# A change to a kernel

A Trainium2 kernel in raw Bass. Each change is traced through the code before it is run; then its result is given, and at the end why.

## The inputs

From the reference program:

~~~python
kernel_name = 'mk_dlrm_tower_d1_rec_r8_e3bb91'
~~~

The reference program's inputs, by name, type and shape:

~~~text
r_bottom_output: float32 [2048, 128]
ids: int32 [2048, 26]
tbl_0: float32 [125000, 128]
tbl_1: float32 [12500, 128]
tbl_2: float32 [12500, 128]
tbl_3: float32 [1000, 128]
tbl_4: float32 [1000, 128]
tbl_5: float32 [12500, 128]
tbl_6: float32 [1250, 128]
tbl_7: float32 [12500, 128]
tbl_8: float32 [12500, 128]
tbl_9: float32 [1000, 128]
tbl_10: float32 [1250, 128]
tbl_11: float32 [12500, 128]
tbl_12: float32 [12500, 128]
tbl_13: float32 [1000, 128]
tbl_14: float32 [1000, 128]
tbl_15: float32 [12500, 128]
tbl_16: float32 [1250, 128]
tbl_17: float32 [1000, 128]
tbl_18: float32 [1250, 128]
tbl_19: float32 [12500, 128]
tbl_20: float32 [1000, 128]
tbl_21: float32 [1000, 128]
tbl_22: float32 [1000, 128]
tbl_23: float32 [1000, 128]
tbl_24: float32 [1000, 128]
tbl_25: float32 [1000, 128]
W_top1: float32 [479, 512]
b_top1: float32 [512]
W_top2: float32 [512, 256]
b_top2: float32 [256]
W_top3: float32 [256, 1]
~~~

## The kernel

This version passes the check below. Lines that stand in the diff are not repeated here, as marked.

~~~python
from contextlib import ExitStack
import concourse.bass as bass
from concourse import mybir
P = 128
D = 128
# ... lines 6 to 32 stand in the diff
        def psum(name, shape):
            return ctx.enter_context(nc.psum_tensor(name, shape, F32))
# ... lines 35 to 47 stand in the diff
        w1_lo = sb("w1_lo", [P, K1, HIDDEN1], F32R)
        w2_hi = sb("w2_hi", [P, M1, HIDDEN2], F32R)
        w2_lo = sb("w2_lo", [P, M1, HIDDEN2], F32R)
        b1_sb = sb("b1_sb", [P, M1])
# ... lines 52 to 117 stand in the diff
        def _(pool):
            pool.memset(identity[:], 0.0).then_inc(identity_zero, 1)
            pool.wait_ge(identity_zero, 1)
            pool.affine_select(out=identity[:], in_=identity[:], compare_op=ALU.not_equal, fill=1.0,
                               base=0, pattern=[[-1, P]], channel_multiplier=1).then_inc(identity_ready, 1)
            with pool.Fori(0, BLOCKS) as b:
                for q in range(BLOCK_TILES):
# ... lines 125 to 310 stand in the diff
    from concourse.bass_utils import run_bass_kernel_spmd
    a = {name: np.asarray(v) for name, v in inputs.items()}
    at, pairs = layer1_rows()
    w1 = np.zeros((P, K1, HIDDEN1), np.float32)
    w1[:, :PAIR_TILES][at >= 0] = a["W_top1"][at[at >= 0]]
# ... lines 316 to 322 stand in the diff
        "in_b2": a["b_top2"].reshape(M2, P).T,
        "in_w3": a["W_top3"].reshape(M2, P).T,
    }
    for f in range(TABLES):
        arrays[f"in_tbl_{f}"] = a[f"tbl_{f}"]
    arrays = {name: np.ascontiguousarray(x) for name, x in arrays.items()}
    nc = bacc.Bacc("TRN2", target_bir_lowering=False, num_devices=1)
# ... lines 330 to 336 stand in the diff
    return r.results[0]["out"]
~~~

## The check

Each version is built for the chip and then run in the instruction-level simulator with its race detector on. The run must end, and the outputs must be finite and agree with the reference within bounds. A version can fail by a data race, a semaphore race, a deadlock, NaN or inf, wrong values, a read of memory that it has not written, or a refusal by the build. The simulator fills memory that was never written with NaN and refuses most reads of bytes that still belong to an earlier tile.

## Change 1, to the kernel above

~~~diff
--- before.py
+++ after.py
@@ -6,27 +6,43 @@
 BATCH = 2048
 TABLES = 26
 SLOTS = TABLES + 1
+PITCH = 32
 BLOCK_TILES = 4
 BLOCKS = BATCH // (P * BLOCK_TILES)
 TILES = BLOCKS * BLOCK_TILES
 BLOCK = P * BLOCK_TILES
 HIDDEN1, HIDDEN2 = 512, 256
 M1, M2 = HIDDEN1 // P, HIDDEN2 // P
+ONEHOT = [3, 4, 9, 13, 14, 17, 20, 21]
+ONEHOT_ROWS = 1000
+CHUNKS = 8
+ROW_PARTS = ONEHOT_ROWS // CHUNKS
+NH = len(ONEHOT)
+GATHERED = [f for f in range(TABLES) if f not in ONEHOT]
+NG = len(GATHERED)
+SLOT_TABLES = GATHERED + ONEHOT
 GROUP = 4
-GROUPS = -(-TABLES // GROUP)
+GROUPS = -(-NG // GROUP)
+SIZES = [min(GROUP, NG - GROUP * g) for g in range(GROUPS)]
+BLOCK_GROUPS = BLOCK_TILES * GROUPS
 RING = 2
-SIZES = [min(GROUP, TABLES - GROUP * g) for g in range(GROUPS)]
 QUADRANT = 32
-COLUMNS = [7, 7, 6, 6]
-COLUMNS_FROM = [1, 8, 15, 21]
-PAIR_TILES = max(COLUMNS)
+HALVES = 2 * BLOCK_TILES
+HALF_QUADS = P // 8
+GRAM_COLUMNS = SLOTS - 1
+COLUMNS_FROM = [15, 19, 23, 11]
+PAIR_TILES = 4
+COLUMN_ROWS = [c + PAIR_TILES - 1 for c in COLUMNS_FROM]
+ASIDE = 10
+FREE_ROW = QUADRANT * 3 + COLUMN_ROWS[3]
+ASIDE_AT = [[10, 8], [9, 7, 2], [6, 5, 4, 3], [1]]
 K1 = PAIR_TILES + 1
 F32 = mybir.dt.float32
 F32R = mybir.dt.float32r
 I32 = mybir.dt.int32
 ALU = mybir.AluOpType
 ACT = mybir.ActivationFunctionType
-def dlrm_tower(nc, xT, ids, tables, w1, b1, w2, b2, w3, out):
+def dlrm_tower(nc, xT, ids, onehot_ids, row_numbers, gathered, onehot_tables, w1, b1, w2, b2, w3, out):
     with ExitStack() as ctx:
         def sb(name, shape, dt=F32):
             return ctx.enter_context(nc.sbuf_tensor(name, shape, dt))
@@ -35,13 +51,19 @@
         def sem(name):
             return ctx.enter_context(nc.semaphore(name))
         identity = sb("identity", [P, P])
-        index = [sb(f"index{h}", [P, 2 * TABLES], I32) for h in range(2)]
-        rows = sb("rows", [P, RING, TABLES, D])
-        features = sb("features", [P, BLOCK_TILES, P, SLOTS])
+        index = [sb(f"index{h}", [P, 2 * NG], I32) for h in range(2)]
+        rows = sb("rows", [P, RING, NG, D])
+        features = sb("features", [P, BLOCK_TILES, P, PITCH])
         bottom = sb("bottom", [P, BATCH])
         bottom_hi = sb("bottom_hi", [P, BLOCK], F32R)
         bottom_lo = sb("bottom_lo", [P, BLOCK], F32R)
+        row_number = sb("row_number", [P, CHUNKS])
+        table_raw = sb("table_raw", [P, CHUNKS, D])
+        table_hi = sb("table_hi", [P, 2, CHUNKS, D], F32R)
+        table_lo = sb("table_lo", [P, 2, CHUNKS, D], F32R)
+        wanted = sb("wanted", [P, 2, BLOCK], I32)
         pairs = sb("pairs", [P, 2, PAIR_TILES, P])
+        aside = sb("aside", [P, 2, ASIDE, P])
         pairs_hi = sb("pairs_hi", [P, PAIR_TILES, BLOCK], F32R)
         pairs_lo = sb("pairs_lo", [P, PAIR_TILES, BLOCK], F32R)
         w1_hi = sb("w1_hi", [P, K1, HIDDEN1], F32R)
@@ -52,66 +74,134 @@
         b2_sb = sb("b2_sb", [P, M2])
         w3_sb = sb("w3_sb", [P, M2])
         h1 = sb("h1", [P, 2, BLOCK])
-        h1_hi = sb("h1_hi", [P, M1, BLOCK], F32R)
-        h1_lo = sb("h1_lo", [P, M1, BLOCK], F32R)
         h2 = sb("h2", [P, M2, BLOCK])
         y_sb = sb("y_sb", [P, TILES])
-        late = features[:, 2:4].rearrange("p q b s -> p (q b s)")
-        w1_raw = late[:, 0:K1 * HIDDEN1].rearrange("p (k n) -> p k n", k=K1)
-        w2_raw = late[:, K1 * HIDDEN1:K1 * HIDDEN1 + M1 * HIDDEN2].rearrange("p (k n) -> p k n", k=M1)
+        onehot = sb("onehot", [P, CHUNKS, BLOCK], F32R)
+        h1_hi = onehot[:, 0:M1]
+        h1_lo = onehot[:, M1:2 * M1]
+        w1_raw = aside[:].rearrange("p r c n -> p (r c n)").rearrange("p (k n) -> p k n", k=K1)
+        w2_raw = h1[:].rearrange("p r n -> p (r n)").rearrange("p (k n) -> p k n", k=M1)
         turned = psum("turned", [P, 2, GROUP, P])
-        gram = psum("gram", [P, 2, P // 4, QUADRANT])
+        gram = psum("gram", [P, 2, HALF_QUADS, 64])
         acc = psum("acc", [P, 2, BLOCK])
         index_landed = [sem(f"index_landed{h}") for h in range(2)]
         rows_landed = [[sem(f"rows_landed{r}_{g}") for g in range(GROUPS)] for r in range(RING)]
         bottom_landed = sem("bottom_landed")
+        raw_landed = sem("raw_landed")
+        wanted_landed = [sem(f"wanted_landed{r}") for r in range(2)]
         w1_landed = sem("w1_landed")
         w2_landed = sem("w2_landed")
         small_landed = sem("small_landed")
+        row_number_landed = sem("row_number_landed")
+        aside_landed = [sem(f"aside_landed{r}") for r in range(2)]
+        out_landed = sem("out_landed")
         identity_zero = sem("identity_zero")
         identity_ready = sem("identity_ready")
-        pairs_cleared = sem("pairs_cleared")
-        weights_split = sem("weights_split")
         transposed = sem("transposed")
         grammed = sem("grammed")
+        onehot_used = sem("onehot_used")
         accumulated = sem("accumulated")
         turned_out = sem("turned_out")
         act_regrouped = sem("act_regrouped")
         acc_out = sem("acc_out")
+        table_high = sem("table_high")
+        weights_high = sem("weights_high")
         dve_regrouped = sem("dve_regrouped")
+        table_split = sem("table_split")
+        onehot_ready = sem("onehot_ready")
+        weights_split = sem("weights_split")
+        cleared = sem("cleared")
         slot0_ready = sem("slot0_ready")
+        bottom_high = sem("bottom_high")
         bottom_split = sem("bottom_split")
         pairs_high = sem("pairs_high")
         pairs_split = sem("pairs_split")
         h1_high = sem("h1_high")
         h1_split = sem("h1_split")
-        out_landed = sem("out_landed")
+        gate = {name: sem(f"gate_{name}") for name in ("sp", "pool", "dve")}
+        PRIME_TRANSPOSED = RING * GROUPS
         PRIME_TURNED = 2
-        PRIME_ROWS = RING * GROUPS
-        PRIME_TILES = 4
-        FILLS = M1 + M2 + 1
-        gate = {name: sem(f"gate_{name}") for name in ("sp", "pool", "dve")}
-        def gated(eng, name, sem, count):
-            eng.wait_ge(sem, count)
-            eng.sem_inc(gate[name], 1)
+        PRIME_GRAMMED = HALVES
+        PRIME_REGROUPED = 2
+        PRIME_PAIRS = 2
+        PRIME_H1 = 2
+        MLP_FILLS = M1 + M2 + 1
+        ACT_QUADRANTS = (0, 1, 2)
+        DVE_QUADRANTS = (3,)
+        def fills_before(b):
+            return b * (NH + MLP_FILLS) + NH
+        def fills_before_round(r):
+            return 0 if isinstance(r, int) and r == 0 else fills_before(r - 1)
+        def at_least(eng, semaphore, count):
+            if not (isinstance(count, int) and count <= 0):
+                eng.wait_ge(semaphore, count)
+        def gated(eng, name, semaphore, count):
+            at_least(eng, semaphore, count)
+            if not isinstance(count, int):
+                eng.sem_inc(gate[name], 1)
+        def block_of(t, b):
+            return t[:, bass.ds(b * BLOCK, BLOCK)]
         block = ctx.enter_context(nc.Block())
         @block.sync
         def _(sp):
-            for h in range(2):
-                sp.dma_start(index[h][:], ids[0, h]).then_inc(index_landed[h], 16)
+            def load_raw(r, i):
+                at_least(sp, table_split, r * NH + i)
+                sp.dma_start(table_raw[0:ROW_PARTS], onehot_tables[i].rearrange("(p c) d -> p c d", c=CHUNKS)).then_inc(
+                    raw_landed, 16)
+            def load_wanted(r, i):
+                gated(sp, "sp", onehot_ready, (r * NH + (i - 1 if i >= 2 else 0)) * CHUNKS)
+                sp.dma_start(wanted[:, i % 2, :], onehot_ids[i:i + 1, bass.ds(r * BLOCK, BLOCK)].to_broadcast([P, BLOCK])
+                             ).then_inc(wanted_landed[i % 2], 16)
+            def load_index(b, h):
+                for r in range(RING):
+                    for g in range(GROUPS):
+                        gated(sp, "sp", rows_landed[r][g], 16 * SIZES[g] * (2 * (b - 1) + h + 1))
+                sp.dma_start(index[h][:], ids[bass.ds(b, 1), h].rearrange("o p i -> (o p) i")).then_inc(
+                    index_landed[h], 16)
+            def move_aside(b, q):
+                at_least(sp, act_regrouped, b * HALVES + 2 * q + 2 + PRIME_REGROUPED)
+                at_least(sp, dve_regrouped, b * HALVES + 2 * q + 2 + PRIME_REGROUPED)
+                for k in range(PAIR_TILES):
+                    row = FREE_ROW
+                    for c in ASIDE_AT[k]:
+                        sp.dma_start(pairs[row:row + c, q % 2, k, :], aside[0:c, q % 2, c - 1, :]).then_inc(
+                            aside_landed[q % 2], 16)
+                        row += c
+            def later_tables(r):
+                for i in range(2, NH):
+                    load_wanted(r, i)
+                    if i + 1 < NH:
+                        load_raw(r, i + 1)
+            sp.dma_start(index[0][:], ids[0, 0]).then_inc(index_landed[0], 16)
+            load_raw(0, 0)
+            load_wanted(0, 0)
+            sp.dma_start(row_number[:], row_numbers).then_inc(row_number_landed, 16)
+            sp.dma_start(index[1][:], ids[0, 1]).then_inc(index_landed[1], 16)
+            load_wanted(0, 1)
+            load_raw(0, 1)
             sp.dma_start(bottom[:], xT).then_inc(bottom_landed, 16)
             sp.dma_start(w1_raw, w1).then_inc(w1_landed, 16)
             sp.dma_start(w2_raw, w2).then_inc(w2_landed, 16)
             for to, of in ((b1_sb, b1), (b2_sb, b2), (w3_sb, w3)):
                 sp.dma_start(to[:], of).then_inc(small_landed, 16)
+            load_raw(0, 2)
+            later_tables(0)
             with sp.Fori(0, BLOCKS - 1) as b:
-                for h in range(2):
-                    for r in range(RING):
-                        for g in range(GROUPS):
-                            gated(sp, "sp", rows_landed[r][g], b * (2 * 16 * SIZES[g]) + 16 * SIZES[g] * (h + 1))
-                    sp.dma_start(index[h][:], ids[bass.ds(b + 1, 1), h].rearrange("o p i -> (o p) i")).then_inc(
-                        index_landed[h], 16)
-            sp.wait_ge(acc_out, 1 + FILLS * BLOCKS)
+                load_index(b + 1, 0)
+                load_raw(b + 1, 0)
+                load_wanted(b + 1, 0)
+                load_wanted(b + 1, 1)
+                move_aside(b, 0)
+                move_aside(b, 1)
+                load_raw(b + 1, 1)
+                load_index(b + 1, 1)
+                move_aside(b, 2)
+                load_raw(b + 1, 2)
+                move_aside(b, 3)
+                later_tables(b + 1)
+            for q in range(BLOCK_TILES):
+                move_aside(BLOCKS - 1, q)
+            sp.wait_ge(acc_out, fills_before(BLOCKS - 1) + MLP_FILLS)
             sp.dma_start(out, y_sb[:]).then_inc(out_landed, 16)
             sp.wait_ge(out_landed, 16)
         @block.gpsimd
@@ -125,186 +215,303 @@
                     if q % 2 == 0:
                         pool.wait_ge(index_landed[q // 2], b * 16 + 16)
                     for g in range(GROUPS):
-                        gated(pool, "pool", transposed, b * (BLOCK_TILES * GROUPS) + q * GROUPS + g + 1)
+                        if g == 0:
+                            gated(pool, "pool", transposed, b * BLOCK_GROUPS + q * GROUPS + 2)
+                        if g == 2:
+                            gated(pool, "pool", transposed, b * BLOCK_GROUPS + (q + 1) * GROUPS)
                         for f in range(GROUP * g, GROUP * g + SIZES[g]):
-                            at = (q % 2) * TABLES + f
+                            at = (q % 2) * NG + f
                             pool.indirect_dma_start(
-                                out=rows[:, q % RING, f, :], out_offset=None, in_=tables[f],
+                                out=rows[:, q % RING, f, :], out_offset=None, in_=gathered[f],
                                 in_offset=bass.IndirectOffsetOnAxis(ap=index[q // 2][:, at:at + 1], axis=0),
                             ).then_inc(rows_landed[q % RING][g], 16)
+        FIRST, REST = range(0, 3), range(3, GROUPS)
+        AFTER_HALF = {0: (2, FIRST), 1: (2, REST), 3: (3, FIRST), 4: (3, REST), 6: (4, FIRST), 7: (4, REST)}
         @block.tensor
         def _(pe):
-            pe.sem_inc(transposed, PRIME_ROWS)
-            pe.sem_inc(grammed, PRIME_TILES)
-            def transpose_tile(b, q):
-                for g in range(GROUPS):
+            pe.sem_inc(transposed, PRIME_TRANSPOSED)
+            pe.sem_inc(grammed, PRIME_GRAMMED)
+            def transpose_groups(b, q, groups):
+                for g in groups:
                     n = q * GROUPS + g
-                    pe.wait_ge(rows_landed[q % RING][g], b * (2 * 16 * SIZES[g]) + 16 * SIZES[g] * (q // 2 + 1))
-                    pe.wait_ge(turned_out, b * (BLOCK_TILES * GROUPS) + n + 1)
+                    pe.wait_ge(rows_landed[q % RING][g], 16 * SIZES[g] * (2 * b + q // 2 + 1))
+                    pe.wait_ge(turned_out, b * BLOCK_GROUPS + n - 1 + PRIME_TURNED)
                     for i in range(SIZES[g]):
                         last = pe.transpose(turned[:, n % 2, i, :], rows[:, q % RING, GROUP * g + i, :], identity[:])
                     last.then_inc(transposed, 1)
-            def gram_tile(b, q):
-                pe.wait_ge(turned_out, b * (BLOCK_TILES * GROUPS) + (q + 1) * GROUPS + PRIME_TURNED)
-                pe.wait_ge(slot0_ready, b * BLOCK_TILES + q + 1)
-                pe.wait_ge(act_regrouped, b * BLOCK_TILES + q + 1)
-                pe.wait_ge(dve_regrouped, b * BLOCK_TILES + q + 1)
-                for i in range(P):
-                    s = i % 4
-                    last = pe.matmul(gram[QUADRANT * s:QUADRANT * s + SLOTS, q % 2, i // 4, 0:SLOTS - 1],
-                                     features[:, q, i, :], features[:, q, i, 1:SLOTS], start=True, stop=True)
+            def onehot_lookups(r):
+                for i in range(NH):
+                    base = fills_before_round(r)
+                    at_least(pe, acc_out, base if i == 0 else base + i - 1)
+                    at_least(pe, table_split, r * NH + i + 1)
+                    for c in range(CHUNKS):
+                        at_least(pe, onehot_ready, (r * NH + i) * CHUNKS + c + 1)
+                        pe.matmul(acc[:, i % 2, :], table_hi[0:ROW_PARTS, i % 2, c, :], onehot[0:ROW_PARTS, c, :],
+                                  start=(c == 0), stop=False)
+                        last = pe.matmul(acc[:, i % 2, :], table_lo[0:ROW_PARTS, i % 2, c, :],
+                                         onehot[0:ROW_PARTS, c, :], start=False, stop=(c == CHUNKS - 1))
+                        if c < CHUNKS - 1:
+                            last.then_inc(onehot_used, 1)
+                    last.then_inc(accumulated, 1)
+            def gram_half(b, half):
+                q = half // 2
+                if half % 2 == 0:
+                    pe.wait_ge(turned_out, b * BLOCK_GROUPS + (q + 1) * GROUPS + PRIME_TURNED)
+                pe.wait_ge(act_regrouped, b * HALVES + half - 1 + PRIME_REGROUPED)
+                pe.wait_ge(dve_regrouped, b * HALVES + half - 1 + PRIME_REGROUPED)
+                for i in range(P // 4):
+                    at = 64 * (half % 2) + 2 * i
+                    up = 64 * (i % 2)
+                    two = features[:, q, at:at + 2, :]
+                    last = pe.matmul(gram[up:up + 64, half % 2, i // 2, 0:2 * GRAM_COLUMNS],
+                                     two.rearrange("d b s -> d (b s)"), two[:, :, 1:SLOTS], start=True, stop=True)
                 last.then_inc(grammed, 1)
             def product(to, w_hi, w_lo, x_hi, x_lo, first, last):
                 pe.matmul(to, w_hi, x_hi, start=first, stop=False)
                 pe.matmul(to, w_hi, x_lo, start=False, stop=False)
                 return pe.matmul(to, w_lo, x_hi, start=False, stop=last)
-            pe.wait_ge(identity_ready, 1)
-            with pe.Fori(0, BLOCKS) as b:
-                transpose_tile(b, 0)
-                for q in range(BLOCK_TILES):
-                    if q + 1 < BLOCK_TILES:
-                        transpose_tile(b, q + 1)
-                    gram_tile(b, q)
-                pe.wait_ge(weights_split, 4)
-                pe.wait_ge(bottom_split, b * 2 + 2)
+            def mlp(b, fill, base):
+                pe.wait_ge(bottom_split, b + 1)
                 for m in range(M1):
-                    if m != 1:
-                        pe.wait_ge(acc_out, b * FILLS + max(m - 1, 0) + 1)
+                    pe.wait_ge(acc_out, base + max(fill - 1, 0))
+                    to = acc[:, fill % 2, :]
                     at = slice(m * P, (m + 1) * P)
                     for k in (PAIR_TILES, *range(PAIR_TILES)):
                         if k == 0 and m == 0:
-                            pe.wait_ge(pairs_split, b * BLOCK_TILES + BLOCK_TILES + 2)
+                            pe.wait_ge(pairs_split, b * BLOCK_TILES + BLOCK_TILES + PRIME_PAIRS)
                         x_hi, x_lo = ((bottom_hi[:], bottom_lo[:]) if k == PAIR_TILES
                                       else (pairs_hi[:, k, :], pairs_lo[:, k, :]))
-                        last = product(acc[:, m % 2, :], w1_hi[:, k, at], w1_lo[:, k, at], x_hi, x_lo,
+                        last = product(to, w1_hi[:, k, at], w1_lo[:, k, at], x_hi, x_lo,
                                        k == PAIR_TILES, k == PAIR_TILES - 1)
                     last.then_inc(accumulated, 1)
-                for m in range(M2):
-                    pe.wait_ge(acc_out, b * FILLS + M1 - 1 + m + 1)
-                    at = slice(m * P, (m + 1) * P)
-                    for k in range(M1):
-                        if m == 0:
-                            pe.wait_ge(h1_split, b * M1 + k + 1 + 2)
-                        last = product(acc[:, m, :], w2_hi[:, k, at], w2_lo[:, k, at], h1_hi[:, k, :], h1_lo[:, k, :],
-                                       k == 0, k == M1 - 1)
-                    last.then_inc(accumulated, 1)
-                pe.wait_ge(acc_out, b * FILLS + M1 + M2 + 1)
+                    fill += 1
+                pe.wait_ge(acc_out, base + fill)
+                at = [slice(m * P, (m + 1) * P) for m in range(M2)]
+                for k, m in [(k, m) for ks in (range(M1 - 1), (M1 - 1,)) for m in range(M2) for k in ks]:
+                    if m == 0:
+                        pe.wait_ge(h1_split, b * M1 + k + 1 + PRIME_H1)
+                    last = product(acc[:, (fill + m) % 2, :], w2_hi[:, k, at[m]], w2_lo[:, k, at[m]],
+                                   h1_hi[:, k, :], h1_lo[:, k, :], k == 0, k == M1 - 1)
+                    if k == M1 - 1:
+                        last.then_inc(accumulated, 1)
+                fill += M2
+                pe.wait_ge(acc_out, base + fill)
                 for q in range(BLOCK_TILES):
                     for k in range(M2):
-                        last = pe.matmul(acc[:, 0, q:q + 1], h2[:, k, q * P:(q + 1) * P], w3_sb[:, k:k + 1],
+                        last = pe.matmul(acc[:, fill % 2, q:q + 1], h2[:, k, q * P:(q + 1) * P], w3_sb[:, k:k + 1],
                                          start=(k == 0), stop=(k == M2 - 1))
                 last.then_inc(accumulated, 1)
-        def regroup(eng, copy, q, quadrants):
+            def block_steps(b, more):
+                pe.wait_ge(slot0_ready, b + 1)
+                for half in range(HALVES):
+                    gram_half(b, half)
+                    if half in AFTER_HALF and (more or AFTER_HALF[half][0] < BLOCK_TILES):
+                        transpose_groups(b, *AFTER_HALF[half])
+                if more:
+                    onehot_lookups(b + 1)
+                    transpose_groups(b, BLOCK_TILES + 1, range(GROUPS))
+                mlp(b, NH if more else 0, fills_before(b))
+            onehot_lookups(0)
+            pe.wait_ge(identity_ready, 1)
+            for q in range(2):
+                transpose_groups(0, q, range(GROUPS))
+            pe.wait_ge(acc_out, NH)
+            pe.wait_ge(cleared, 2)
+            pe.wait_ge(weights_split, 2)
+            with pe.Fori(0, BLOCKS - 1) as b:
+                block_steps(b, True)
+            block_steps(BLOCKS - 1, False)
+        def regroup(copy, half, quadrants):
+            q, at = half // 2, 64 * (half % 2)
             for s in quadrants:
+                first = (s % 2) * GRAM_COLUMNS - 1
+                def of(n, c, columns):
+                    return gram[QUADRANT * s:QUADRANT * s + n, half % 2, :, first + c:first + c + columns].rearrange(
+                        "f t k -> f k t")
+                def to(t, start, n, columns):
+                    return t[start:start + n, q % 2, 0:columns, at:at + 64].rearrange(
+                        "f k (t s) -> f s k t", s=4)[:, s]
+                copy(to(aside, 0, ASIDE, ASIDE), of(ASIDE, 1, ASIDE))
                 for j in range(4):
-                    at = COLUMNS_FROM[j] - 1
-                    last = copy(
-                        pairs[QUADRANT * j:QUADRANT * j + SLOTS, q % 2, 0:COLUMNS[j], :].rearrange(
-                            "f k (t s) -> f s k t", s=4)[:, s],
-                        gram[QUADRANT * s:QUADRANT * s + SLOTS, q % 2, :, at:at + COLUMNS[j]].rearrange(
-                            "f t k -> f k t"))
+                    last = copy(to(pairs, QUADRANT * j, COLUMN_ROWS[j], PAIR_TILES),
+                                of(COLUMN_ROWS[j], COLUMNS_FROM[j], PAIR_TILES))
             return last
         @block.scalar
         def _(act):
             act.sem_inc(turned_out, PRIME_TURNED)
-            act.sem_inc(act_regrouped, 2)
-            act.sem_inc(acc_out, 1)
-            def turned_tile(b, q):
-                act.wait_ge(grammed, b * BLOCK_TILES + q + 1)
-                if q == 2:
-                    act.wait_ge(weights_split, 4)
-                for g in range(GROUPS):
+            act.sem_inc(act_regrouped, PRIME_REGROUPED)
+            def turned_groups(b, q, groups):
+                act.wait_ge(grammed, b * HALVES + 2 * q + 2 - HALVES + PRIME_GRAMMED)
+                for g in groups:
                     n = q * GROUPS + g
-                    act.wait_ge(transposed, b * (BLOCK_TILES * GROUPS) + n + 1 + PRIME_ROWS)
+                    act.wait_ge(transposed, b * BLOCK_GROUPS + n + 1 + PRIME_TRANSPOSED)
                     at = 1 + GROUP * g
-                    nc.scalar.copy(features[:, q, :, at:at + SIZES[g]].rearrange("d b f -> d f b"),
+                    nc.scalar.copy(features[:, q % BLOCK_TILES, :, at:at + SIZES[g]].rearrange("d b f -> d f b"),
                                    turned[:, n % 2, 0:SIZES[g], :]).then_inc(turned_out, 1)
-            def regroup_tile(b, q):
-                act.wait_ge(grammed, b * BLOCK_TILES + q + 1 + PRIME_TILES)
-                act.wait_ge(pairs_split, b * BLOCK_TILES + q + 1)
-                regroup(act, nc.scalar.copy, q, (0, 1)).then_inc(act_regrouped, 1)
+            def regroup_half(b, half):
+                act.wait_ge(grammed, b * HALVES + half + 1 + PRIME_GRAMMED)
+                act.wait_ge(pairs_split, b * BLOCK_TILES + half // 2 - 1 + PRIME_PAIRS)
+                regroup(nc.scalar.copy, half, ACT_QUADRANTS).then_inc(act_regrouped, 1)
+            def table_high_part(r, i):
+                act.wait_ge(raw_landed, 16 * (r * NH + i + 1))
+                at_least(act, accumulated, fills_before_round(r) + i - 1 if i >= 2 else 0)
+                nc.scalar.copy(table_hi[0:ROW_PARTS, i % 2], table_raw[0:ROW_PARTS]).then_inc(table_high, 1)
+            def onehot_out(r):
+                for i in range(NH):
+                    act.wait_ge(accumulated, fills_before_round(r) + i + 1)
+                    nc.scalar.copy(features[:, :, :, 1 + NG + i].rearrange("d q b -> d (q b)"),
+                                   acc[:, i % 2, :]).then_inc(acc_out, 1)
+                    if i + 2 < NH:
+                        table_high_part(r, i + 2)
+            def mlp_out(b, fill, base):
+                for m in range(M1):
+                    act.wait_ge(accumulated, base + fill + 1)
+                    act.wait_ge(h1_split, b * M1 + m - 1 + PRIME_H1)
+                    nc.scalar.activation(h1[:, m % 2, :], acc[:, fill % 2, :], ACT.Relu,
+                                         bias=b1_sb[:, m:m + 1]).then_inc(acc_out, 1)
+                    fill += 1
+                for m in range(M2):
+                    act.wait_ge(accumulated, base + fill + 1)
+                    nc.scalar.activation(h2[:, m, :], acc[:, fill % 2, :], ACT.Relu,
+                                         bias=b2_sb[:, m:m + 1]).then_inc(acc_out, 1)
+                    fill += 1
+                act.wait_ge(accumulated, base + fill + 1)
+                nc.scalar.copy(y_sb[:, bass.ds(b * BLOCK_TILES, BLOCK_TILES)],
+                               acc[:, fill % 2, 0:BLOCK_TILES]).then_inc(acc_out, 1)
+            def block_steps(b, more):
+                for half in range(HALVES):
+                    if half in AFTER_HALF and (more or AFTER_HALF[half][0] < BLOCK_TILES):
+                        turned_groups(b, *AFTER_HALF[half])
+                    regroup_half(b, half)
+                    if more and half in (1, 3):
+                        table_high_part(b + 1, half // 2)
+                if more:
+                    onehot_out(b + 1)
+                    turned_groups(b, BLOCK_TILES + 1, range(GROUPS))
+                mlp_out(b, NH if more else 0, fills_before(b))
+            table_high_part(0, 0)
+            table_high_part(0, 1)
+            act.wait_ge(w1_landed, 16)
+            nc.scalar.copy(w1_hi[:], w1_raw).then_inc(weights_high, 1)
+            act.wait_ge(w2_landed, 16)
+            nc.scalar.copy(w2_hi[:], w2_raw).then_inc(weights_high, 1)
+            onehot_out(0)
+            for q in range(2):
+                turned_groups(0, q, range(GROUPS))
             act.wait_ge(small_landed, 3 * 16)
-            act.wait_ge(pairs_cleared, 1)
-            with act.Fori(0, BLOCKS) as b:
-                turned_tile(b, 0)
-                turned_tile(b, 1)
-                turned_tile(b, 2)
-                regroup_tile(b, 0)
-                turned_tile(b, 3)
-                for q in range(1, BLOCK_TILES):
-                    regroup_tile(b, q)
-                for m in range(M1):
-                    act.wait_ge(accumulated, b * FILLS + m + 1)
-                    act.wait_ge(h1_split, b * M1 + m + 1)
-                    nc.scalar.activation(h1[:, m % 2, :], acc[:, m % 2, :], ACT.Relu,
-                                         bias=b1_sb[:, m:m + 1]).then_inc(acc_out, 1)
-                for m in range(M2):
-                    act.wait_ge(accumulated, b * FILLS + M1 + m + 1)
-                    nc.scalar.activation(h2[:, m, :], acc[:, m, :], ACT.Relu,
-                                         bias=b2_sb[:, m:m + 1]).then_inc(acc_out, 1)
-                act.wait_ge(accumulated, b * FILLS + FILLS)
-                nc.scalar.copy(y_sb[:, bass.ds(b * BLOCK_TILES, BLOCK_TILES)],
-                               acc[:, 0, 0:BLOCK_TILES]).then_inc(acc_out, 1)
+            act.wait_ge(cleared, 2)
+            act.wait_ge(weights_split, 2)
+            with act.Fori(0, BLOCKS - 1) as b:
+                block_steps(b, True)
+            block_steps(BLOCKS - 1, False)
         @block.vector
         def _(dve):
-            dve.sem_inc(dve_regrouped, 2)
-            dve.sem_inc(pairs_split, 2)
-            dve.sem_inc(h1_split, 2)
-            dve.memset(pairs[:], 0.0).then_inc(pairs_cleared, 1)
-            dve.wait_ge(w1_landed, 16)
-            dve.tensor_copy(w1_hi[:], w1_raw).then_inc(weights_split, 1)
-            dve.wait_ge(w2_landed, 16)
-            dve.tensor_copy(w2_hi[:], w2_raw).then_inc(weights_split, 1)
-            dve.wait_ge(weights_split, 2)
-            dve.tensor_tensor(w1_lo[:], w1_raw, w1_hi[:], ALU.subtract).then_inc(weights_split, 1)
-            dve.tensor_tensor(w2_lo[:], w2_raw, w2_hi[:], ALU.subtract).then_inc(weights_split, 1)
-            dve.wait_ge(weights_split, 4)
-            dve.wait_ge(bottom_landed, 16)
-            dve.wait_ge(pairs_cleared, 1)
+            dve.sem_inc(dve_regrouped, PRIME_REGROUPED)
+            dve.sem_inc(pairs_split, PRIME_PAIRS)
+            dve.sem_inc(h1_split, PRIME_H1)
+            def table_low_part(r, i):
+                dve.wait_ge(table_high, r * NH + i + 1)
+                dve.tensor_tensor(table_lo[0:ROW_PARTS, i % 2], table_raw[0:ROW_PARTS], table_hi[0:ROW_PARTS, i % 2],
+                                  ALU.subtract).then_inc(table_split, 1)
+            def onehot_chunk(r, i, c):
+                if c == 0:
+                    uses = (NH + 1 - i % 2) // 2
+                    dve.wait_ge(wanted_landed[i % 2], 16 * (r * uses + i // 2 + 1))
+                if i >= 1:
+                    if c < CHUNKS - 1:
+                        dve.wait_ge(onehot_used, (r * NH + i - 1) * (CHUNKS - 1) + c + 1)
+                    else:
+                        dve.wait_ge(accumulated, fills_before_round(r) + i)
+                dve.tensor_scalar(onehot[0:ROW_PARTS, c, :], wanted[0:ROW_PARTS, i % 2, :],
+                                  row_number[0:ROW_PARTS, c:c + 1], None, ALU.is_equal).then_inc(onehot_ready, 1)
+            def later_onehots(r):
+                for i in range(1, NH):
+                    if i >= 2:
+                        table_low_part(r, i)
+                    for c in range(CHUNKS):
+                        onehot_chunk(r, i, c)
+            def fill_slot0(b):
+                gated(dve, "dve", slot0_ready, b)
+                dve.tensor_copy(features[:, :, :, 0].rearrange("d q b -> d (q b)"), block_of(bottom, b)).then_inc(
+                    slot0_ready, 1)
+            def split_bottom(b):
+                gated(dve, "dve", bottom_split, b)
+                dve.tensor_copy(bottom_hi[:], block_of(bottom, b)).then_inc(bottom_high, 1)
+                gated(dve, "dve", bottom_high, b + 1)
+                dve.tensor_tensor(bottom_lo[:], block_of(bottom, b), bottom_hi[:], ALU.subtract).then_inc(bottom_split, 1)
+            def regroup_half(b, half):
+                dve.wait_ge(grammed, b * HALVES + half + 1 + PRIME_GRAMMED)
+                dve.wait_ge(pairs_split, b * BLOCK_TILES + half // 2 - 1 + PRIME_PAIRS)
+                regroup(dve.tensor_copy, half, DVE_QUADRANTS).then_inc(dve_regrouped, 1)
             def split_tile(b, q):
-                if q == 0:
-                    pass
-                dve.wait_ge(act_regrouped, b * BLOCK_TILES + q + 1 + 2)
-                dve.wait_ge(dve_regrouped, b * BLOCK_TILES + q + 1 + 2)
+                dve.wait_ge(act_regrouped, b * HALVES + 2 * q + 2 + PRIME_REGROUPED)
+                dve.wait_ge(dve_regrouped, b * HALVES + 2 * q + 2 + PRIME_REGROUPED)
+                dve.wait_ge(aside_landed[q % 2], 16 * ASIDE * (2 * b + q // 2 + 1))
                 at = slice(q * P, (q + 1) * P)
                 dve.tensor_copy(pairs_hi[:, :, at], pairs[:, q % 2]).then_inc(pairs_high, 1)
                 dve.wait_ge(pairs_high, b * BLOCK_TILES + q + 1)
                 dve.tensor_tensor(pairs_lo[:, :, at], pairs[:, q % 2], pairs_hi[:, :, at],
                                   ALU.subtract).then_inc(pairs_split, 1)
-            with dve.Fori(0, BLOCKS) as b:
-                for q in range(BLOCK_TILES):
-                    gated(dve, "dve", grammed, b * BLOCK_TILES + q + 1)
-                    dve.tensor_copy(features[:, q, :, 0],
-                                    bottom[:, bass.ds(b * BLOCK + q * P, P)]).then_inc(slot0_ready, 1)
-                gated(dve, "dve", acc_out, b * FILLS + 1)
-                dve.tensor_copy(bottom_hi[:], bottom[:, bass.ds(b * BLOCK, BLOCK)]).then_inc(bottom_split, 1)
-                gated(dve, "dve", bottom_split, b * 2 + 1)
-                dve.tensor_tensor(bottom_lo[:], bottom[:, bass.ds(b * BLOCK, BLOCK)], bottom_hi[:],
-                                  ALU.subtract).then_inc(bottom_split, 1)
-                for q in range(BLOCK_TILES):
-                    dve.wait_ge(grammed, b * BLOCK_TILES + q + 1 + PRIME_TILES)
-                    dve.wait_ge(pairs_split, b * BLOCK_TILES + q + 1)
-                    regroup(dve, dve.tensor_copy, q, (2, 3)).then_inc(dve_regrouped, 1)
-                    split_tile(b, q)
+            def block_steps(b, more):
+                for half in range(HALVES):
+                    regroup_half(b, half)
+                    if half % 2 == 0 and half:
+                        split_tile(b, half // 2 - 1)
+                    if more:
+                        if half in (2, 4):
+                            table_low_part(b + 1, half // 2 - 1)
+                        onehot_chunk(b + 1, 0, half)
+                if more:
+                    fill_slot0(b + 1)
+                split_tile(b, BLOCK_TILES - 1)
+                if more:
+                    later_onehots(b + 1)
                 for m in range(M1):
-                    dve.wait_ge(acc_out, b * FILLS + m + 1 + 1)
+                    dve.wait_ge(acc_out, fills_before(b) + (NH if more else 0) + m + 1)
                     dve.tensor_copy(h1_hi[:, m, :], h1[:, m % 2, :]).then_inc(h1_high, 1)
                     dve.wait_ge(h1_high, b * M1 + m + 1)
                     dve.tensor_tensor(h1_lo[:, m, :], h1[:, m % 2, :], h1_hi[:, m, :],
                                       ALU.subtract).then_inc(h1_split, 1)
+                if more:
+                    split_bottom(b + 1)
+            dve.memset(pairs[:], 0.0).then_inc(cleared, 1)
+            table_low_part(0, 0)
+            dve.wait_ge(row_number_landed, 16)
+            for c in range(CHUNKS):
+                onehot_chunk(0, 0, c)
+            table_low_part(0, 1)
+            dve.memset(features[:, :, :, SLOTS:PITCH].rearrange("d q b s -> d (q b) s"), 0.0).then_inc(cleared, 1)
+            dve.wait_ge(bottom_landed, 16)
+            fill_slot0(0)
+            split_bottom(0)
+            later_onehots(0)
+            dve.wait_ge(weights_high, 2)
+            dve.tensor_tensor(w1_lo[:], w1_raw, w1_hi[:], ALU.subtract).then_inc(weights_split, 1)
+            dve.tensor_tensor(w2_lo[:], w2_raw, w2_hi[:], ALU.subtract).then_inc(weights_split, 1)
+            dve.wait_ge(weights_split, 2)
+            dve.wait_ge(cleared, 2)
+            with dve.Fori(0, BLOCKS - 1) as b:
+                block_steps(b, True)
+            block_steps(BLOCKS - 1, False)
 def layer1_rows():
     import numpy as np
+    feature = [0] + [1 + t for t in SLOT_TABLES]
     number = {}
     for f in range(SLOTS):
         for g in range(f + 1, SLOTS):
-            number[f, g] = len(number)
+            number[f, g] = number[g, f] = len(number) // 2
     at = np.full((P, PAIR_TILES), -1)
-    for j in range(4):
-        for k in range(COLUMNS[j]):
+    for k in range(PAIR_TILES):
+        for j in range(4):
             g = COLUMNS_FROM[j] + k
             for f in range(g):
-                at[QUADRANT * j + f, k] = number[f, g]
-    return at, len(number)
+                at[QUADRANT * j + f, k] = number[feature[f], feature[g]]
+        row = FREE_ROW
+        for g in ASIDE_AT[k]:
+            for f in range(g):
+                at[row + f, k] = number[feature[f], feature[g]]
+            row += g
+    return at, len(number) // 2
 def kernel(**inputs):
     import numpy as np
     import concourse.bacc as bacc
@@ -316,7 +523,9 @@
     w1[:, PAIR_TILES] = a["W_top1"][pairs:]
     arrays = {
         "in_xT": a["r_bottom_output"].reshape(P, TILES, D).transpose(2, 1, 0).reshape(D, BATCH),
-        "in_ids": a["ids"].reshape(P, BLOCKS, 2, 2 * TABLES).transpose(1, 2, 0, 3),
+        "in_ids": a["ids"][:, GATHERED].reshape(P, BLOCKS, 2, 2 * NG).transpose(1, 2, 0, 3),
+        "in_onehot_ids": a["ids"][:, ONEHOT].reshape(P, TILES, NH).transpose(2, 1, 0).reshape(NH, BATCH),
+        "in_row_numbers": np.arange(P * CHUNKS, dtype=np.float32).reshape(P, CHUNKS),
         "in_w1": w1,
         "in_b1": a["b_top1"].reshape(M1, P).T,
         "in_w2": a["W_top2"].reshape(M1, P, HIDDEN2).transpose(1, 0, 2),
@@ -330,7 +539,8 @@
     ap = {name: nc.dram_tensor(name, x.shape, mybir.dt.from_np(x.dtype), kind="ExternalInput").ap()
           for name, x in arrays.items()}
     out = nc.dram_tensor("out", (BATCH, 1), F32, kind="ExternalOutput").ap()
-    dlrm_tower(nc, ap["in_xT"], ap["in_ids"], [ap[f"in_tbl_{f}"] for f in range(TABLES)],
+    dlrm_tower(nc, ap["in_xT"], ap["in_ids"], ap["in_onehot_ids"], ap["in_row_numbers"],
+               [ap[f"in_tbl_{f}"] for f in GATHERED], [ap[f"in_tbl_{f}"] for f in ONEHOT],
                ap["in_w1"], ap["in_b1"], ap["in_w2"], ap["in_b2"], ap["in_w3"],
                out.rearrange("(p t) o -> p (t o)", p=P))
     r = run_bass_kernel_spmd(nc, [arrays], core_ids=[0])
~~~

### Trace

1. Hunks, in order.
- Constants: 8 one-hot tables (`NH`=8) and 18 gathered (`NG`=18, `GROUPS`=5, `SIZES`=[4,4,4,4,2]), `PITCH`=32, a new pair layout with an `aside` part.
- Buffers: `index`, `rows`, `features` resized; `row_number`, `table_raw/hi/lo`, `wanted`, `aside`, `onehot` added; `h1_hi/h1_lo` alias `onehot`, `w1_raw` aliases `aside`, `w2_raw` aliases `h1`; `gram` becomes [128,2,16,64].
- Semaphores and fill counting (`fills_before`) rewritten.
- SP, Pool, PE, ACT and DVE programs rewritten, the last block peeled on all but Pool.
- `layer1_rows` and host arrays rewritten.

2. Space, in bytes per partition: identity 512, index 288, rows 18432, features 65536, bottom 8192, bottom_hi/lo 4096, row_number 32, table_raw 4096, table_hi and lo 16384, wanted 4096, pairs 4096, aside 10240, pairs_hi/lo 16384, w1 20480, w2 8192, biases and w3 32, h1 4096, h2 4096, y 64, onehot 16384. The sum is 205728. The Trainium skill's SBUF page gives about 208 KiB usable, so about 7,100 remain. PSUM: turned 4096, gram 8192, acc 4096, exactly 16 KiB in eight banks.

3. Pair layout. `two` holds two samples at pitch 32, so `"d b s -> d (b s)"` merges to 64 stationary columns, and the moving side is 2×26=52. Sample 2i+b' lands in quadrant s=2(i%2)+b', slot t=i//2, hence sample 4t+s, which is what `(t s)` with `s=4` writes. For odd s, `first`=25; with c=23 the slice is 48:52, inside 52. For even s, `first`=-1 and c≥1. Slots are 256 bytes, eight to a bank, so no output crosses banks.
Columns 15–18, 19–22, 23–26, 11–14 and aside 1–10 cover 1..26 once. `FREE_ROW`=96+14=110; 10+8, 9+7+2 and 6+5+4+3 each fill 18 rows to 128, and the last chunk uses one. Stray rows hold finite numbers and get zero weights; the rest is zeroed by `memset(pairs[:], 0.0)`. `number[f, g] = number[g, f] = len(number) // 2` evaluates the right side once, giving 351.

4. Unwritten bytes? Columns 27..31 of `features` are read by the wide stationary operand. The memset of `SLOTS:PITCH` raises `cleared` to 2 and PE waits for 2. One-hot slots 19..26 come from `onehot_out`, covered by `pe.wait_ge(acc_out, NH)` at first and by mlp's `acc_out` waits in later blocks. The lookups read only partitions 0..124 of the tables and `onehot`, all written. Row p*8+c agrees between `row_numbers` and the `(p c) d` load. All eight tables in `ONEHOT` have 1000 rows by the input list.

5. Fill counts. Eight lookups run, then 15 fills per looping block, so base is 8, 23, 38, and 53 for the last. `fills_before(b)`=15b+8 matches. Does local parity `fill % 2` collide at block ends? Local fill 14 uses bank 0 and the next lookup 0 also uses bank 0; its wait is the full `base`, meaning everything drained. Lookup i waits `base+i-1`, so fill i-2 is out. In mlp, fill 12 waits for all twelve, and the two second-layer groups occupy separate banks, so neither group's start clears the other's bits. The final store waits for 53+7=60, the true total.

6. Aliases. Is `onehot` rewritten while mlp still reads `h1_hi`? The first chunk for round b+2 follows `regroup_half(b+1, 0)`, which waits for a `grammed` that PE issues after mlp(b); the skill's TensorE page says matmuls complete in program order. The opposite direction: DVE's h1 split waits for `acc_out` of an mlp fill, issued after all lookups. Within a round, `onehot_used` at (r*8+i-1)*7+c+1 protects chunks 0..6 and `accumulated` protects chunk 7. `aside` and `h1` get new writes only after ACT and DVE wait `weights_split, 2`.

7. Transposes. The prime of 10 on `transposed` gives Pool real counts (q-2)*5+2 before groups 0 and 1, and (q-1)*5 before group 2, so each row slot has been read. n runs 0..29 with 20 per block, parity continuous; PE's `turned_out` wait leaves group n-2 drained. For q=4, ACT's wait on `grammed` is really 8b+2, both halves of tile 0, before `features[0]` is overwritten.

8. Gram and aside. PE needs regroup of half-2 before reusing its two banks. ACT reads quadrants 0–2 and DVE quadrant 3, so a shared bank is not shared in a quadrant. `pairs` and `aside` parity is released by `pairs_split` at real 4b+q-1. Ten DMAs per tile go on `aside_landed[q%2]`, waited at 160 multiples; the next ten on that semaphore follow a regroup that itself follows the split of tile q-2, so partial counts of two sets cannot mix.

9. Single-buffer loads. `load_raw(r,i)` waits for all earlier `table_split`, after both ACT and DVE readers. `load_wanted(r,i)` for i≥2 waits (r*8+i-1)*8, table i-2 finished; 4 uses per parity match the landing counts. `table_hi` for i≥2 waits for lookup i-2; DVE inherits that through `table_high`. Index reload counts 16*SIZES*(2b+h+1) match the four tiles per block.

10. Cycle? SP in block b: raw 0, aside 0 and 1, raw 1, index 1, aside 2, raw 2, aside 3. ACT makes high part 0 after half 1 and part 1 after half 3; part 1 needs raw 1, which needs low part 0, done by DVE at half 2 after `split_tile(0)`, fed by aside 0. Aside 1 needs half 3's regroup, which ACT does before part 1. Raw 2 needs low part 1 at half 4, after split 1. Aside 3 follows. Lookups then pull raws 3..7 one at a time: raw 4 waits for low part 3, whose chunks of table 2 need only wanted 2, already issued. Next-block index 0 is loaded at the block start, ahead of q=4's gathers. At the start, w1, w2 and bottom are sent after raw 1, which needs only split 1. No cycle is found.

11. Legality. DVE `is_equal` takes int32 data with an fp32 [125,1] scalar from partition 0, so both inputs begin in one quadrant. Ids below 1000 are exact in fp32. ACT writing F32R hi parts and the 3-D moving operand against a flat output of 52 depend on builder checks not shown. DVE read-after-writes are guarded, for example by `bottom_high` and `pairs_high`.

12. Forecast: a pass. The riskiest access is `h1_hi`/`h1_lo` inside `onehot`, closed by the `grammed` wait in `regroup_half` ahead of the first one-hot chunk. What remains is a builder refusal of a new operand form.

Verdict before the run: it passes the check (chance of passing: 84 in 100).

### Result

The version passed the check.

## Why change 1 passed

A near version deadlocked:

~~~text
DeadlockException: Deadlock detected!
simulate(): machine quiescent with 40 timeline(s) still parked — deadlock:
  core 0 I-2346: parked on SemWait { wait: SyncWait { sync_type: semaphore, id: 116, ant_name: Some("w1_landed"), wait_mode: sem_ge_imm, wait_value: Some(16), wait_reg: None }, receive_overhead_ns: 8 }
  core 0 I-2987: parked on SemWait { wait: SyncWait { sync_type: semaphore, id: 118, ant_name: Some("small_landed"), wait_mode: sem_ge_imm, wait_value: Some(64), wait_reg: None }, receive_overhead_ns: 11 }
[cut]
~~~

From that version to this one:

~~~diff
--- before.py
+++ after.py
@@ -93,4 +93,5 @@
         w2_landed = sem("w2_landed")
         small_landed = sem("small_landed")
+        row_number_landed = sem("row_number_landed")
         aside_landed = [sem(f"aside_landed{r}") for r in range(2)]
         out_landed = sem("out_landed")
@@ -175,14 +176,14 @@
             load_raw(0, 0)
             load_wanted(0, 0)
-            sp.dma_start(row_number[:], row_numbers).then_inc(small_landed, 16)
+            sp.dma_start(row_number[:], row_numbers).then_inc(row_number_landed, 16)
             sp.dma_start(index[1][:], ids[0, 1]).then_inc(index_landed[1], 16)
             load_wanted(0, 1)
             load_raw(0, 1)
             sp.dma_start(bottom[:], xT).then_inc(bottom_landed, 16)
-            load_raw(0, 2)
             sp.dma_start(w1_raw, w1).then_inc(w1_landed, 16)
             sp.dma_start(w2_raw, w2).then_inc(w2_landed, 16)
             for to, of in ((b1_sb, b1), (b2_sb, b2), (w3_sb, w3)):
                 sp.dma_start(to[:], of).then_inc(small_landed, 16)
+            load_raw(0, 2)
             later_tables(0)
             with sp.Fori(0, BLOCKS - 1) as b:
@@ -398,5 +399,5 @@
             for q in range(2):
                 turned_groups(0, q, range(GROUPS))
-            act.wait_ge(small_landed, 4 * 16)
+            act.wait_ge(small_landed, 3 * 16)
             act.wait_ge(cleared, 2)
             act.wait_ge(weights_split, 2)
@@ -476,5 +477,5 @@
             dve.memset(pairs[:], 0.0).then_inc(cleared, 1)
             table_low_part(0, 0)
-            dve.wait_ge(small_landed, 4 * 16)
+            dve.wait_ge(row_number_landed, 16)
             for c in range(CHUNKS):
                 onehot_chunk(0, 0, c)
~~~

The startup order on SP is the tight place. In the near version `load_raw(0, 2)` stood ahead of w1, w2 and the three small loads, and waits for `table_split` 2. The second increment comes from `table_low_part(0, 1)`, which DVE reaches only after `dve.wait_ge(small_landed, 4 * 16)`. That 64 needs the row-number load plus the three small loads queued behind `load_raw(0, 2)`: a cycle. The message fits: a wait for `small_landed` 64 (DVE's, since ACT, the other engine that waits for 64, is still parked at `w1_landed`) and one for `w1_landed` 16, which only ACT makes, after both first high parts.

The rule comes from the code: a wait on an in-order queue holds back everything behind it.

This version cuts the cycle twice. `dve.wait_ge(row_number_landed, 16)` needs only a load issued before any SP wait that blocks, so low part 1 follows. And `load_raw(0, 2)` now comes after the small loads, which sit behind only `load_raw(0, 1)`, needing `table_split` 1 from low part 0. By the code either cut alone would do (not run). ACT's 48 on `small_landed` matches the three remaining loads.

On a chip. No chip run of this version is shown, and a pass in the simulator leaves that open.

The trace in hindsight. The forecast was right. Step 10 decided it: "At the start, w1, w2 and bottom are sent after raw 1, which needs only split 1" closes half of the risk. It never follows DVE's `row_number_landed` wait between low parts 0 and 1, the other half.

Step 10 is false in "need only wanted 2, already issued". Chunks 0 to 6 of table 2 also wait for `onehot_used` (8 to 14 in round 0), and chunk 7 for `accumulated` 2. Lookups 0 and 1 need no `acc_out` in round 0, and in later rounds only the fills before that round, so no cycle follows.

Recounted and sound: 205728 bytes, bases 8, 23, 38, 53 and the final 60. The pass settles step 11's builder doubt. Step 12 named a different riskiest access.

To carry over. When startup loads share one in-order issuing queue with loads that wait on compute, check that each consumer's first waits are fed by loads issued before any wait that this consumer releases only after them, including the last load counted on a shared semaphore.
